# A change to a kernel

A Trainium2 kernel in raw Bass. Each change is traced through the code before it is run; then its result is given, and at the end why.

## The inputs

The reference program's inputs, by name, type and shape:

~~~text
x: float32 [3125, 256]
src: int32 [53125]
dst: int32 [53125]
edge_attr_10: float32 [53125, 10]
edge_attr_4: float32 [53125, 4]
L0_gnn_Wq: float32 [256, 256]
L0_gnn_bq: float32 [256]
L0_gnn_Wk: float32 [256, 256]
L0_gnn_bk: float32 [256]
L0_gnn_Wv: float32 [256, 256]
L0_gnn_bv: float32 [256]
L0_gnn_Ws: float32 [256, 256]
L0_gnn_bs: float32 [256]
L0_mix_Wqkv: float32 [1536, 256]
L0_mix_Wout: float32 [256, 512]
L0_mix_bout: float32 [256]
L0_ffn_gate_w: float32 [256, 8]
L0_ffn_gate_b: float32 [8]
L0_ffn_w1: float32 [8, 256, 1024]
L0_ffn_b1: float32 [8, 1024]
L0_ffn_w2: float32 [8, 1024, 256]
L0_ffn_b2: float32 [8, 256]
L1_gnn_w_00_0: float32 [64, 64]
L1_gnn_w_11_0: float32 [64, 64]
L1_gnn_w_01_1: float32 [64, 64]
L1_gnn_w_10_1: float32 [64, 64]
L1_gnn_fc_w1: float32 [10, 64]
L1_gnn_fc_w2: float32 [64, 1]
L1_mix_Wq: float32 [256, 256]
L1_mix_bq: float32 [256]
L1_mix_Wk: float32 [256, 256]
L1_mix_bk: float32 [256]
L1_mix_Wv: float32 [256, 256]
L1_mix_bv: float32 [256]
L1_mix_Wfc: float32 [256, 256]
L1_mix_bfc: float32 [256]
L1_ffn_W_gat: float32 [256, 16]
L1_ffn_att_src: float32 [4, 4]
L1_ffn_att_dst: float32 [4, 4]
L1_ffn_b_gat: float32 [16]
L1_ffn_ln_gamma: float32 [16]
L1_ffn_ln_beta: float32 [16]
L1_ffn_W1: float32 [4, 256, 512]
L1_ffn_b1: float32 [4, 512]
L1_ffn_W2: float32 [4, 512, 256]
L1_ffn_b2: float32 [4, 256]
L1_ffn_edge_index: int32 [2, 32768]
~~~

## The kernel

This version passes the check below. Parts that the changes do not touch are left out, as marked.

~~~python
import itertools
from contextlib import ExitStack
import concourse.bass as bass
from concourse import mybir
from concourse.bass import ds
F32 = mybir.dt.float32
I32 = mybir.dt.int32
BF = mybir.dt.bfloat16
ALU = mybir.AluOpType
ACT = mybir.ActivationFunctionType
AX = mybir.AxisListType
P = 128
N = 3125
D = 256
NB = (N + P - 1) // P
NPAD = NB * P
LAST = N - (NB - 1) * P
KC = D // P
# ... lines 19 to 33 left out
NH = NB + 1
H2 = 4
assert T1 % U == 0 and T2 % U == 0
B5 = 5
# ... lines 38 to 40 left out
CAP = -(-5 * N // (4 * NE))
SLOTS = NE * CAP
NX = 4
# ... lines 44 to 46 left out
class Chain:
    def __init__(self, eng, sem, base=0):
        self.eng, self.sem, self.base, self.n = eng, sem, base, 0
    def link(self, ins):
        self.n += 1
        ins.then_inc(self.sem, 1)
        self.eng.wait_ge(self.sem, self.base + self.n)
# ... lines 54 to 61 left out
    def sb(self, name, shape, dt=F32):
        return self.stack.enter_context(self.nc.sbuf_tensor(name, shape, dt))
    def ps(self, name, shape, dt=F32):
        return self.stack.enter_context(self.nc.psum_tensor(name, shape, dt))
    def sem(self, name):
        sem = self.nc.alloc_semaphore(name)
        Scope.used.append(sem)
        return sem
# ... lines 70 to 74 left out
def wide(ap, shape):
    return ap.to_broadcast(shape)
# ... lines 77 to 139 left out
        self.link = s.sb(name + "link", [P, 2, groups])
# ... lines 141 to 147 left out
        self.turned = [s.ps(name + f"turned{j}", [P, 512]) for j in range(2)]
        self.wide_end = self.turned[0]
        self.block_dram = nc.dram_tensor(name + "block_of_step", [groups * P], I32, kind="Internal").ap()
        self.flagged, self.blocked, self.loaded, self.cmp_done, self.spread, self.ready, self.got, self.chain, self.flipped, self.bdone = (
            s.sem(name + x) for x in ("flagged", "blocked", "loaded", "cmp_done", "spread", "ready", "got", "chain", "flipped", "bdone"))
# ... lines 153 to 224 left out
        c.link(v.scalar_tensor_tensor(out=cut[:, 5], in0=cut[:, 2], scalar=float(P), in1=cut[:, 4],
                                      op0=ALU.mult, op1=ALU.add))
# ... lines 227 to 246 left out
        c.link(v.scalar_tensor_tensor(out=flags[:, :, :], in0=tmp[:, :, :], scalar=RESET, in1=valid[:, :, :],
                                      op0=ALU.mult, op1=ALU.mult))
# ... lines 249 to 287 left out
        bank = [s.ps(name + f"bank{j}", [P, 4, P]) for j in range(min(J, 8))]
        assert J <= 4
        run = ExpertPass(nc, k, s, name + "x_", x1, xnT)
        chain, turned, masked, summed, across, carried, back, final, expd, gone = (
            s.sem(name + q) for q in ("chain", "turned", "masked", "summed", "across", "carried", "back", "final", "expd", "gone"))
# ... lines 293 to 397 left out
        self.noted, self.chain, self.inverse, self.rooted = (s.sem(name + q) for q in ("noted", "chain", "inverse", "rooted"))
# ... lines 399 to 404 left out
        parts, t, chain, inverse, rooted = self.parts, self.t, self.chain, self.inverse, self.rooted
# ... lines 406 to 475 left out
        bank = [s.ps(f"turn_bank{j}", [P, 512]) for j in range(8)]
        turned, kept = s.sem("turned"), s.sem("kept")
# ... lines 478 to 500 left out
def normed_block(nc, k, act, b, slot, sem):
    nc.scalar.activation(slot, k.X[:, ds(b, 1), :].rearrange("p b d -> p (b d)"), ACT.Identity,
                         bias=k.shift[:, ds(b, 1)], scale=k.rstd[:, ds(b, 1)]).then_inc(sem, 1)
AT_COUNT, AT_CUTS, AT_MARK = 1, 5, 11
def project0(nc, k, pj, q_parts, kv_tab, pairs, e):
    PER = 5
    LASTT = NB // B5 - 1
    with Scope(nc) as s:
        xn = s.sb("p0_xn", [P, B5, D])
        bias = s.sb("p0_bias", [P, 3 * D])
        xT = s.sb("p0_xT", [P, B5, KC, P])
# ... lines 512 to 519 left out
        ps_t = s.ps("p0_t", [P, KC, P])
# ... lines 521 to 524 left out
        normed, turned, kept, ab_done, ab_used, m_done, squared, k_kept, heads, chain, zeroed, centred, dotted = (
# ... lines 526 to 529 left out
        spread, biased = s.sem("p0_spread"), s.sem("p0_biased")
# ... lines 531 to 533 left out
        with nc.Block(no_gpsimd_drain=True) as block:
            @block.scalar
            def _(act):
                act.sem_inc(k_kept, 1)
                def norm(b, j):
                    act.wait_ge(turned, b + 1)
                    normed_block(nc, k, act, b, xn[:, j, :], normed)
                def turn(i, last=False):
                    for j in range(B5):
                        b = i * B5 + j
                        if not (last and j == B5 - 1):
                            norm(b + 1, (j + 1) % B5)
                        act.wait_ge(m_done, b + 1)
                        nc.scalar.activation(sq[:, :, :], ps_m[:, :, :], ACT.Square).then_inc(squared, 1)
                        nc.scalar.activation(kv[:, j, 0:K8, :], ps_m[:, 0:K8, :], ACT.Copy).then_inc(k_kept, 1)
                        act.wait_ge(inverse, b + 1)
                        nc.scalar.activation(st[:, 2, 0:K8], st[:, 1, 0:K8], ACT.Sqrt).then_inc(rooted, 1)
# ... lines 551 to 575 left out
                    def link(n, ins):
                        ins.then_inc(split, 1)
                        pool.wait_ge(split, i * (5 * B5) + (n + 1))
# ... lines 579 to 590 left out
            def _(pe):
                def turned_block(b, j):
                    pe.wait_ge(normed, b + 1)
                    pe.wait_ge(kept, b + 1)
                    for c in range(KC):
                        ins = nc.tensor.transpose(ps_t[:, c, :], xn[:, j, c * P:(c + 1) * P], k.ident[:, :])
                    ins.then_inc(turned, 1)
# ... lines 598 to 603 left out
                def turn(i, last=False):
                    for j in range(B5):
                        b = i * B5 + j
                        pe.wait_ge(kept, b + 2)
                        pe.wait_ge(ab_used, b + 1)
                        for ps, lo, n in ((ps_a, 0, 512), (ps_b, 512, 256)):
                            for c in range(KC):
                                ins = nc.tensor.matmul(ps[:, 0:n], xT[:, j, c, :], pj.Wqkv[:, c, lo:lo + n],
                                                       start=(c == 0), stop=(c == KC - 1))
                        ins.then_inc(ab_done, 1)
                        if not (last and j == B5 - 1):
                            turned_block(b + 1, (j + 1) % B5)
                        pe.wait_ge(k_kept, b + 1)
                        pe.wait_ge(heads, b + 1)
                        for n in range(2):
                            for c in range(KC):
                                ins = nc.tensor.matmul(ps_m[:, 8 * n:8 * n + 8, :].rearrange("p h d -> p (h d)"), xT[:, j, c, :],
                                                       pj.mix_kvT[:, c, n * 512:(n + 1) * 512], start=(c == 0), stop=(c == KC - 1))
                        ins.then_inc(m_done, 1)
                        product((j - 1) % B5)
                        if b == AT_COUNT + 2:
                            steps.widen(pe)
                        if b == AT_MARK + 5:
                            steps.flip(pe)
# ... lines 628 to 644 left out
            def _(dve):
# ... lines 646 to 661 left out
                def keep(b, j):
                    dve.wait_ge(turned, b + B5 + 1)
                    v.tensor_copy(xT[:, j], ps_t[:, :, :]).then_inc(kept, 1)
                def turn(i, first=False, last=False):
                    c = Chain(dve, chain, i * (PER * B5))
                    for j in range(B5):
                        b = i * B5 + j
                        if not first:
                            dve.wait_ge(out[j], i * 16)
                        dve.wait_ge(parted, b + 1)
                        dve.wait_ge(ab_done, b + 1)
                        v.tensor_tensor(qkv[:, j, 0:512], ps_a[:, :], bias[:, 0:512], ALU.add)
                        v.tensor_tensor(qkv[:, j, 512:768], ps_b[:, 0:D], bias[:, 512:768], ALU.add).then_inc(ab_used, 1)
                        if not (last and j == B5 - 1):
                            keep(b + 1, (j + 1) % B5)
                        dve.wait_ge(squared, b + 1)
                        c.link(v.tensor_reduce(st[:, 0], sq[:, :, :], AX.X, ALU.add))
                        c.link(v.tensor_scalar(st[:, 0], st[:, 0], 1.0 / DH, EPS, ALU.mult, ALU.add))
                        c.link(v.reciprocal(st[:, 1], st[:, 0]))
                        c.link(v.tensor_tensor(st[:, 1, 0:K8], st[:, 1, 0:K8], st[:, 1, K8:MH], ALU.mult))
                        dve.sem_inc(inverse, 1)
                        dve.wait_ge(rooted, b + 1)
                        c.link(v.tensor_tensor(kv[:, j, K8:MH, :], ps_m[:, K8:MH, :], wide(st[:, 2, 0:K8].unsqueeze(2), [P, K8, DH]), ALU.mult))
                        dve.sem_inc(heads, 1)
                        if b == AT_COUNT:
                            steps.count(dve)
                        if b == AT_CUTS:
                            steps.cuts_begin(dve)
                        if b == AT_CUTS + 1:
                            steps.cuts_end(dve)
                        if b == AT_MARK:
                            steps.mark_rows(dve)
                        if b == AT_MARK + 1:
                            steps.mark_valid(dve)
                        if b == AT_MARK + 2:
                            steps.mark_flags(dve, 0)
                        if b == AT_MARK + 3:
                            steps.mark_flags(dve, 1)
                        if b == AT_MARK + 6:
                            steps.settle_rows(dve)
                        if b == AT_MARK + 7:
                            steps.settle_holes(dve)
                    assert c.n == PER * B5
# ... lines 705 to 717 left out
def mixer_matrix0(nc, k, pj):
    with Scope(nc) as s:
        ps = [s.ps(f"g0_{q}", [P, 512]) for q in range(6)]
        t = s.sb("g0_t", [P, 4, D])
        ready, done = s.sem("g0_ready"), s.sem("g0_done")
# ... lines 723 to 757 left out
def attention(nc, k, e, q_parts, kv_tab, acc):
# ... lines 759 to 764 left out
    with Scope(nc) as s:
# ... lines 766 to 771 left out
        nothing = s.sb("at_nothing", [P, W], BF)
# ... lines 773 to 776 left out
        link = s.sb("at_link", [H1, 2, 2, B16])
# ... lines 778 to 788 left out
        ps_t = s.ps("at_t", [P, 512])
# ... lines 790 to 806 left out
        with nc.Block(no_gpsimd_drain=True) as block:
# ... lines 808 to 841 left out
            def _(act):
# ... lines 843 to 856 left out
                def first(j):
# ... lines 858 to 862 left out
                    a(first_hot[:, j % 2:j % 2 + 1], hot_n[:, 4 * j % NHOT, 0:1], ACT.Copy).then_inc(firsted, 1)
# ... lines 864 to 910 left out
            def _(pe):
# ... lines 912 to 957 left out
                for j in range(batches + 1):
# ... lines 959 to 970 left out
                    if j < batches:
                        pe.wait_ge(scored, j + 1)
                        pe.wait_ge(diffed, j)
                        nc.tensor.transpose(by_row, score[:, j % 2].rearrange("p t h -> p (t h)"), k.ident[:, :]).then_inc(turned, 1)
                    if j < batches:
# ... lines 976 to 981 left out
                        nc.tensor.matmul(entering, k.head_row[:, :], ends[:, j % 2, :], start=True, stop=True).then_inc(spread, 1)
                        fetch(at + 11)
                        pe.wait_ge(maxed, j + 1)
                        nc.tensor.transpose(by_max, bwd, k.ident[:, :]).then_inc(returned, 1)
# ... lines 986 to 989 left out
            def _(dve):
# ... lines 991 to 1006 left out
                def reduce(S, x):
# ... lines 1008 to 1011 left out
                    v.tensor_reduce(score[:, hh // 4 % 2, x * Q4:(x + 1) * Q4, :],
                                    kv[:, slot(hh), 0:D].rearrange("p u (h d) -> p u h d", d=HD), AX.X, ALU.add).then_inc(reduced, 1)
# ... lines 1014 to 1030 left out
                def rescale(j):
# ... lines 1032 to 1039 left out
                    row = acc[:, ds(b, 1), D:W].rearrange("p a h -> p (a h)")
# ... lines 1041 to 1051 left out
                for j in range(batches + 1):
# ... lines 1053 to 1093 left out
                    if not last:
# ... lines 1095 to 1100 left out
                        dve.sem_inc(linked, 1)
                        multiply(at + 9)
                        dve.wait_ge(spread, j + 1)
                        c.link(v.tensor_tensor(pick[:, :, :], entering.rearrange("p (a t) -> p a t", t=18)[:, :, 0:B16],
                                               wide(k.step_mask[:, :].unsqueeze(1), [P, 2, B16]), ALU.mult))
                        c.link(v.tensor_reduce(enter[:, :], pick[:, :, :], AX.X, ALU.add))
# ... lines 1107 to 1114 left out
                        if j:
                            dve.wait_ge(faded, j)
                            v.scalar_tensor_tensor(out=fade_diag[:, :], in0=wide(fade[:, h:h + 1], [H1, H1]), scalar=-1.0,
                                                   in1=k.ident[0:H1, 0:H1], op0=ALU.add, op1=ALU.mult).then_inc(squared, 1)
                dve.wait_ge(added, duos)
def combine0(nc, k, acc, stats):
    with Scope(nc) as s:
        xn = s.sb("c0_xn", [P, B5, D])
        bias = s.sb("c0_bias", [P, D])
        spread, ready, biased = (s.sem("c0_" + q) for q in ("spread", "ready", "biased"))
        xT = s.sb("c0_xT", [P, B5, KC, P])
        rd = s.sb("c0_rd", [P, NB, H1])
        ps_t = [s.ps(f"c0_t{j}", [P, 512]) for j in range(2)]
        ps_o = [s.ps(f"c0_o{j}", [P, 512]) for j in range(B5)]
        normed, turned, kept, done, chain = (s.sem("c0_" + q) for q in ("normed", "turned", "kept", "done", "chain"))
        HD = D // H1
# ... lines 1131 to 1140 stand in the diff
                for b in range(NB):
                    pool.wait_ge(normed, b + 1)
                    xb = k.X[:, b, :]
                    nc.gpsimd.tensor_tensor(xb, xb, bias[:, :], ALU.add).then_inc(biased, 1)
            @block.tensor
            def _(pe):
                def turned_block(b, j):
                    pe.wait_ge(normed, b + 1)
                    pe.wait_ge(kept, b + (2 if j == 0 else 1))
                    for c in range(KC):
                        ins = nc.tensor.transpose(ps_t[j % 2][:, c * P:(c + 1) * P], xn[:, j, c * P:(c + 1) * P], k.ident[:, :])
                    ins.then_inc(turned, 1)
                def turn(i, last=False):
                    for j in range(B5):
                        b = i * B5 + j
                        if not (last and j == B5 - 1):
                            turned_block(b + 1, (j + 1) % B5)
                        pe.wait_ge(kept, b + 3)
                        for c in range(KC):
                            ins = nc.tensor.matmul(ps_o[j][:, 0:D], xT[:, j, c, :], k.Ws[:, c, :], start=(c == 0), stop=(c == KC - 1))
                        ins.then_inc(done, 1)
                nc.tensor.matmul(ps_o[0][:, 0:D], k.ones[0:1, :], k.bias_s[:, 0:D], start=True, stop=True).then_inc(spread, 1)
                pe.sem_inc(turned, B5)
                pe.wait_ge(ready, 1)
                turned_block(0, 0)
                for i in range(0, NB // B5 - 1):
                    turn(i)
                turn(NB // B5 - 1, last=True)
            @block.vector
            def _(dve):
# ... lines 1171 to 1191 stand in the diff
                        dve.wait_ge(done, b + 1)
# ... lines 1193 to 1202 stand in the diff
        FC = FE // P
        self.nc, self.a = nc, a
        self.space = s.sb("x0_space", [P, 28, U, P], BF)
        flat = self.space[:, :, :, :].rearrange("p i u d -> p (i u d)").bitcast(F32)
        self.w1 = flat[:, 0:2 * KC * FE].rearrange("p (j c f) -> p j c f", j=2, c=KC)
        self.w2 = flat[:, 2 * KC * FE:2 * KC * FE + 2 * FC * D].rearrange("p (j c f) -> p j c f", j=2, c=FC)
        self.b1 = s.sb("x0_b1", [P, 2, FC])
        self.got = [s.sem(f"x0_got{j}") for j in range(2)]
    def load(self, sp, e):
        self.load1(sp, e)
        self.load2(sp, e)
    def load1(self, sp, e):
        a, j = self.a, e % 2
        sp.dma_start(self.w1[:, j], a["L0_ffn_w1"][e].rearrange("(c p) f -> p c f", p=P)).then_inc(self.got[j], 16)
        sp.dma_start(self.b1[:, j], a["L0_ffn_b1"][e].rearrange("(c p) -> p c", p=P), allow_slow_non_contiguous=True).then_inc(self.got[j], 16)
# ... lines 1218 to 1220 left out
def experts0(nc, k, a, x0, buf, out_buf, pairs, pair, place_i):
# ... lines 1222 to 1224 left out
    with Scope(nc) as s:
        b2 = s.sb("x0_b2", [P, 2, D])
        rows = s.sb("x0_rows", [P, 2, len(TC), D])
        xT = s.sb("x0_xT", [P, 2, KC, CAP])
        hid = s.sb("x0_hid", [P, FC, CAP])
        y = s.sb("x0_y", [P, 2, len(TC), D])
        ps_t = [s.ps(f"x0_t{c}", [P, 512]) for c in range(KC)]
        ps_h = [s.ps(f"x0_h{j}", [P, 512]) for j in range(2)]
        ps_y = [s.ps(f"x0_y{j}", [P, 512]) for j in range(2)]
        turned, kept, h_done, h_kept, y_done, y_kept, used = (
            s.sem("x0_" + q) for q in ("turned", "kept", "h_done", "h_kept", "y_done", "y_kept", "used"))
# ... lines 1236 to 1238 left out
        with nc.Block(no_gpsimd_drain=True) as block:
            @block.sync
            def _(sp):
                for i in range(0, NE // 2):
                    for j in range(2):
                        e = i * 2 + j
                        sp.wait_ge(used, e + 1)
                        for c, (o, n) in enumerate(TC):
                            sp.dma_start(rows[0:n, j, c, :], buf[ds(e * CAP + o, n), :]).then_inc(got[j], 16)
# ... lines 1248 to 1251 left out
                        sp.dma_start(b2[:, j, :], wide(a["L0_ffn_b2"][ds(e, 1), :], [P, D])).then_inc(got[j], 16)
# ... lines 1253 to 1265 left out
            def _(pe):
                pe.sem_inc(used, 2)
                def turn_rows(i, e, j):
                    pe.wait_ge(got[j], i * (16 * NL) + 16 * NL)
                    pe.wait_ge(kept, e + 1)
                    for c in range(KC):
                        for q, (o, n) in enumerate(TC):
                            ins = nc.tensor.transpose(ps_t[c][:, o:o + n], rows[0:n, j, q, c * P:(c + 1) * P], k.ident[0:n, 0:n])
                    ins.then_inc(turned, 1)
                def expert(i, j, last=False):
                    e = i * 2 + j
                    pe.wait_ge(kept, e + 2)
                    for f in range(FC):
                        pe.wait_ge(h_kept, e * FC + (f + 1))
                        for c in range(KC):
                            ins = nc.tensor.matmul(ps_h[f % 2][:, 0:CAP], w1[:, j, c, f * P:(f + 1) * P], xT[:, j, c, :],
# ... lines 1282 to 1293 left out
                    pe.sem_inc(used, 1)
# ... lines 1295 to 1301 left out
            def _(act):
                act.sem_inc(h_kept, 2)
                for i in range(0, NE // 2):
                    for j in range(2):
                        e = i * 2 + j
                        for f in range(FC):
                            act.wait_ge(h_done, e * FC + (f + 1))
                            nc.scalar.activation(hid[:, f, :], ps_h[f % 2][:, 0:CAP], ACT.Relu, bias=b1[:, j, f:f + 1]).then_inc(h_kept, 1)
                        act.wait_ge(y_kept, e * len(TC) + (2 + len(TC)))
                        for q, (o, n) in enumerate(TC):
                            act.dma_start(out_buf[ds(e * CAP + o, n), :], y[0:n, j, q, :]).then_inc(out[j], 16)
# ... lines 1313 to 1315 left out
            def _(dve):
                v = nc.vector
                dve.sem_inc(kept, 1)
                dve.sem_inc(y_kept, 2)
                def keep(e, j):
                    dve.wait_ge(turned, e + 1)
                    v.tensor_copy(xT[:, j, 0, :], ps_t[0][:, 0:CAP])
                    v.tensor_copy(xT[:, j, 1, :], ps_t[1][:, 0:CAP]).then_inc(kept, 1)
                def turn(i, first=False, last=False):
                    for j in range(2):
                        e = i * 2 + j
                        if not (last and j == 1):
                            keep(e + 1, 1 - j)
                        if not first:
                            dve.wait_ge(out[j], i * (16 * len(TC)))
                        for q, (o, n) in enumerate(TC):
                            dve.wait_ge(y_done, e * len(TC) + (q + 1))
                            v.tensor_tensor(y[0:n, j, q, :], ps_y[q % 2][0:n, 0:D], b2[0:n, j, :], ALU.add).then_inc(y_kept, 1)
# ... lines 1334 to 1338 left out
def return0(nc, k, out_buf, slot_i, factor, ef, angular, stats, pairs, pair, place_i, x0):
    with Scope(nc) as s:
# ... lines 1341 to 1344 left out
        chain, cleared, added = s.sem("re_chain"), s.sem("re_cleared"), s.sem("re_added")
        got = [s.sem(f"re_got{g}") for g in range(NB // B5)]
        hidden = [ef.h, x0.w2[:, 0].rearrange("p c f -> p (c f)").rearrange("p (t q) -> p t q", q=ef.Q)]
        ps_h, ps_r = ef.banks(s, "re_ef")
# ... lines 1349 to 1403 left out
def sort_and_route(nc, k, edge_index, pairs, pair, place_i, buf, slot_i, factor, ef, x0):
# ... lines 1405 to 1409 left out
    with Scope(nc) as s:
# ... lines 1411 to 1430 left out
        last = s.sb("so_last", [P, NH, 2 * U])
# ... lines 1432 to 1440 left out
        xn, xT = spare[:, 0:2], spare[:, 2:4].rearrange("p x (c t) -> p x c t", t=P)
# ... lines 1442 to 1444 left out
        S = [P, NB, NE]
# ... lines 1446 to 1454 left out
        ps_t = [s.ps(f"so_t{q}", [P, U // 2, P]) for q in range(2)]
        ps_g = [s.ps(f"so_g{h}", [P, 512]) for h in range(2)]
        ps_c = [ps_s[h].rearrange("p u d -> p (u d)")[:, 0:U * NH] for h in range(2)]
        ps_b = ps_t[0].rearrange("p u d -> p (u d)")[:, 0:2 * NH].rearrange("p (a n) -> p a n", a=2)
        got, iotas, chain, cleared, high, hot, counted, kept, tabled, summed, based = (
            s.sem("so_" + q) for q in ("got", "iotas", "chain", "cleared", "high", "hot", "counted", "kept", "tabled", "summed", "based"))
        turned, lowered, alike, ordered, begun, rounded, split, found, picked, ended, placed = (
            s.sem("so_" + q) for q in ("turned", "lowered", "alike", "ordered", "begun", "rounded", "split", "found", "picked", "ended",
                                       "placed"))
        sought, reduced = (s.sem("so_" + q) for q in ("sought", "reduced"))
        normed, turned_x, kept_x, done, taken, spread = (
            s.sem("r0_" + q) for q in ("normed", "turned", "kept", "done", "taken", "spread"))
        asked, exped, chosen, ranked, routed, zeroed, emptied, ready = (
            s.sem("r0_" + q) for q in ("asked", "exped", "chosen", "ranked", "routed", "zeroed", "emptied", "ready"))
# ... lines 1469 to 1472 left out
        with nc.Block(no_gpsimd_drain=True) as block:
            @block.sync
            def _(sp):
# ... lines 1476 to 1493 left out
                for load, first in ((x0.load1, 2 * LENT), (x0.load2, 2 * LENT + 2 * per)):
                    for e in range(2):
                        sp.wait_ge(turned, 2 * (first + (e + 1) * per))
                        load(sp, e)
            @block.gpsimd
            def _(pool):
# ... lines 1500 to 1510 left out
                for i in range(turns):
                    if i < NB:
                        n = P if i < NB - 1 else LAST
                        pool.wait_ge(ready, i + 1)
# ... lines 1515 to 1527 left out
            def _(pe):
                def turn_block(b):
                    pe.wait_ge(normed, b + 1)
# ... lines 1531 to 1535 left out
                def score_block(b):
                    pe.wait_ge(kept_x, b + 1)
                    if b >= 2:
                        pe.wait_ge(taken, b - 1)
                    for x in range(KC):
                        ins = nc.tensor.matmul(ps_g[b % 2][:, 0:NE], xT[:, b % 2, x, :], k.gate[:, x, :], start=(x == 0), stop=(x == KC - 1))
                    ins.then_inc(done, 1)
                nc.tensor.matmul(ps_g[0][:, 0:NE], k.ones[0:1, :], k.gate_b[:, :], start=True, stop=True).then_inc(spread, 1)
                pe.wait_ge(spread, 2)
# ... lines 1545 to 1781 left out
        self.first, self.turns = first, last - first
# ... lines 1783 to 1820 left out
        self.zeroed, self.got_w, self.hid, self.acted, self.radial, self.taken, self.turned_in = (
            s.sem("ef_" + q) for q in ("zeroed", "got_w", "hid", "acted", "radial", "taken", "turned_in"))
# ... lines 1823 to 1892 left out
def gram1(nc, k, x_tab, sums, e, ef, angular, factor, acc, pairs, pair, place_i):
    with Scope(nc) as s:
        xn = s.sb("g1_xn", [P, B5, D + 1])
# ... lines 1896 to 1901 left out
        bank = [s.ps(f"ef_bank{g}", [P, 4, P]) for g in range(G1)]
        by_step, made, faced, copied, emptied = (s.sem("ef_" + q) for q in ("by_step", "made", "faced", "copied", "emptied"))
        normed, used, zeroed, done, moved = (s.sem("g1_" + q) for q in ("normed", "used", "zeroed", "done", "moved"))
# ... lines 1905 to 1907 left out
        with nc.Block(no_gpsimd_drain=True) as block:
# ... lines 1909 to 1923 left out
            def _(sp):
                for i in range(0, NB // B5):
                    for j in range(B5):
                        sp.wait_ge(laid, i * B5 + j + 1)
                        sp.dma_start(x_tab[ds((i * B5 + j) * P, P), :], xp[:, j, :]).then_inc(out[j], 16)
# ... lines 1929 to 1931 left out
            def _(pe):
                pe.sem_inc(used, B5)
# ... lines 1934 to 1936 left out
                for i in range(0, NB // B5):
                    for j in range(B5):
                        pe.wait_ge(normed, i * B5 + j + 1)
# ... lines 1940 to 1949 left out
                pe.sem_inc(done, 1)
# ... lines 1951 to 1955 left out
            def _(dve):
                v = nc.vector
                v.memset(zero[:, :], 0.0).then_inc(zeroed, 1)
                v.memset(xn[:, :, D:D + 1], 1.0).then_inc(zeroed, 1)
                def lay(b):
                    j = b % B5
                    dve.wait_ge(normed, b + 1)
# ... lines 1963 to 1965 left out
                    v.tensor_copy(xp[:, j, 64:D].rearrange("p (m i) -> p m i", m=3),
                                  xn[:, j, 64:D].rearrange("p (i m) -> p m i", m=3)).then_inc(laid, 1)
# ... lines 1968 to 1982 left out
                dve.wait_ge(done, 1)
# ... lines 1984 to 1991 left out
def mixer_matrix1(nc, k, sums, G, g_bias, pairs, pair, place_i):
    HD = 32
    with Scope(nc) as s:
# ... lines 1995 to 2001 left out
        step, ready = s.sem("m1x_step"), s.sem("m1x_ready")
# ... lines 2003 to 2005 left out
        with nc.Block(no_gpsimd_drain=True) as block:
# ... lines 2007 to 2010 left out
            def _(pe):
# ... lines 2012 to 2018 left out
                nc.tensor.matmul(ps[2][0:1, 0:D], n_row[:, :], bv, start=False, stop=True).then_inc(ready, 1)
# ... lines 2020 to 2026 left out
                ins.then_inc(ready, 1)
# ... lines 2028 to 2030 left out
                ins.then_inc(ready, 1)
# ... lines 2032 to 2037 left out
                nc.tensor.matmul(ps[2][0:1, 0:D], k.ones[0:1, 0:1], bfc, start=False, stop=True).then_inc(ready, 1)
            @block.vector
            def _(dve):
# ... lines 2041 to 2046 left out
                dve.wait_ge(ready, 1)
# ... lines 2048 to 2050 left out
                dve.wait_ge(ready, 2)
# ... lines 2052 to 2054 left out
                dve.wait_ge(ready, 3)
                v.tensor_copy(t[:, 0, :], ps[0][:, 0:D])
                v.tensor_copy(t[:, 1, :], ps[1][:, 0:D]).then_inc(step, 1)
                dve.wait_ge(ready, 4)
# ... lines 2059 to 2076 left out
        kept = s.sem("cv_kept")
        freed, built, chain, summed, added, scaled = (s.sem("cv_" + q) for q in ("freed", "built", "chain", "summed", "added", "scaled"))
# ... lines 2079 to 2165 left out
def combine1(nc, k, a, acc, G, g_bias, e2, pairs2, stats):
    M = 64
    with Scope(nc) as s:
        xn = s.sb("c1_xn", [P, B5, D])
        bias = s.sb("c1_bias", [P, D])
        spread, ready, biased = (s.sem("c1_" + q) for q in ("spread", "ready", "biased"))
        ac = s.sb("c1_ac", [P, B5, 512])
        xT = s.sb("c1_xT", [P, B5, KC, P])
# ... lines 2174 to 2176 left out
        ps_t, ps_a, ps_o = ([s.ps(f"c1_{q}{j}", [P, 512]) for j in range(2)] for q in "tao")
        got, cleared, wready, normed, turned, kept, done, chain = (
            s.sem("c1_" + q) for q in ("got", "cleared", "wready", "normed", "turned", "kept", "done", "chain"))
        st = Steps(nc, s, k, "s2_", pairs2, C2, G2, e2)
        names = ("L1_gnn_w_00_0", "L1_gnn_w_10_1", "L1_gnn_w_01_1", "L1_gnn_w_11_0")
        with nc.Block(no_gpsimd_drain=True) as block:
# ... lines 2183 to 2199 left out
            def _(pool):
                pool.wait_ge(ready, 1)
                for b in range(NB):
                    pool.wait_ge(normed, b + 1)
                    xb = k.X[:, b, :]
# ... lines 2205 to 2208 left out
            def _(pe):
                def turned_block(b, j):
                    pe.wait_ge(normed, b + 1)
                    pe.wait_ge(kept, b + (2 if j == 0 else 1))
                    for c in range(KC):
                        nc.tensor.transpose(ps_t[j % 2][:, c * P:(c + 1) * P], xn[:, j, c * P:(c + 1) * P], k.ident[:, :])
                    for c in range(4):
                        ins = nc.tensor.transpose(ps_a[j % 2][:, c * P:(c + 1) * P], ac[:, j, c * P:(c + 1) * P], k.ident[:, :])
                    ins.then_inc(turned, 1)
                def turn(i, last=False):
                    for j in range(B5):
                        b = i * B5 + j
                        if not (last and j == B5 - 1):
                            turned_block(b + 1, (j + 1) % B5)
                        pe.wait_ge(kept, b + 3)
                        pe.wait_ge(chain, b + (2 if j == 0 else 1))
                        for c in range(KC):
                            nc.tensor.matmul(ps_o[j % 2][:, 0:D], xT[:, j, c, :], G[:, c, :], start=(c == 0), stop=False)
                        for c in range(4):
                            ins = nc.tensor.matmul(ps_o[j % 2][:, 0:D], aT[:, j, c, :], w[:, c, :], start=False, stop=(c == 3))
                        ins.then_inc(done, 1)
                nc.tensor.matmul(ps_o[0][:, 0:D], k.ones[0:1, :], g_bias[:, :], start=True, stop=True).then_inc(spread, 1)
                pe.sem_inc(turned, B5)
                pe.wait_ge(ready, 1)
                pe.wait_ge(wready, 1)
                turned_block(0, 0)
                turn(0)
                st.widen(pe)
                turn(1)
                turn(2)
                turn(3)
                st.flip(pe)
                turn(4, last=True)
            @block.vector
            def _(dve):
# ... lines 2244 to 2257 left out
                dve.wait_ge(spread, 1)
                v.tensor_copy(bias[:, :], ps_o[0][:, 0:D]).then_inc(ready, 1)
                dve.sem_inc(kept, 2)
                dve.sem_inc(chain, 2)
                def keep(b, j):
                    dve.wait_ge(turned, b + B5 + 1)
                    v.tensor_copy(xT[:, j], ps_t[j % 2][:, 0:D].rearrange("p (c t) -> p c t", t=P))
                    v.tensor_copy(aT[:, j], ps_a[j % 2][:, :].rearrange("p (c t) -> p c t", t=P)).then_inc(kept, 1)
                def turn(i, last=False):
                    for j in range(B5):
                        b = i * B5 + j
                        xb = k.X[:, ds(b, 1), :].rearrange("p a d -> p (a d)")
                        if not (last and j == B5 - 1):
                            keep(b + 1, (j + 1) % B5)
                        dve.wait_ge(biased, b + 1)
                        dve.wait_ge(done, b + 1)
                        v.tensor_tensor(xb, xb, ps_o[j % 2][:, 0:D], ALU.add).then_inc(chain, 1)
                        if b:
                            dve.wait_ge(chain, b + 2)
                            stats.block(b - 1)
                keep(0, 0)
                st.count(dve)
                turn(0)
                turn(1)
                st.cuts(dve)
                turn(2)
                turn(3)
                st.mark(dve)
                turn(4, last=True)
                st.settle(dve)
                dve.wait_ge(chain, NB + 2)
                stats.block(NB - 1)
                stats.end(dve)
GW = 16 + H2
# ... lines 2292 to 2380 stand in the diff
                    c.link(v.tensor_copy(d_parts[:, :, n + 1, :], as_dst[:, :, :]))
SOFT, SUMS = 2, 3
LATE = SOFT + SUMS
EARLY = NB - LATE
class Experts1:
    def __init__(self, nc, s, a):
        self.nc, self.a = nc, a
        self.w1 = s.sb("x1_w1", [P, NX, KC, FX])
        self.w2 = s.sb("x1_w2", [P, NX, FX // P, D])
        self.b1 = s.sb("x1_b1", [P, NX, FX // P])
        self.b2 = s.sb("x1_b2", [P, NX, D])
        self.late = s.sb("x1_late", [P, LATE, NX, D])
        self.got = s.sem("x1_got")
        self.loads = 16 * (2 * NX + 2)
# ... lines 2395 to 2402 left out
class ExpertPass:
    def __init__(self, nc, k, s, name, x1, xnT):
        self.nc, self.k, self.x1, self.xnT = nc, k, x1, xnT
        self.hid = s.sb(name + "hid", [P, 2, FX // P, P])
        self.ps_h = [s.ps(name + f"h{j}", [P, 512]) for j in range(2)]
# ... lines 2408 to 2410 left out
    def hidden(self, pe, b, n, e):
        if n * NX + e >= 2:
            pe.wait_ge(self.h_kept, n * NX + e - 1)
        for f in range(FX // P):
            for c in range(KC):
                ins = self.nc.tensor.matmul(self.ps_h[e % 2][:, f * P:(f + 1) * P], self.x1.w1[:, e, c, f * P:(f + 1) * P],
                                            self.xnT[:, c, b * P:(b + 1) * P], start=(c == 0), stop=(c == KC - 1))
# ... lines 2418 to 2436 left out
    def activate(self, act, n, e):
# ... lines 2438 to 2440 left out
        for f in range(FX // P):
            ins = self.nc.scalar.activation(self.hid[:, e % 2, f, :], self.ps_h[e % 2][:, f * P:(f + 1) * P], ACT.Gelu,
                                            bias=self.x1.b1[:, e, f:f + 1])
        ins.then_inc(self.h_kept, 1)
    def keep(self, dve, n, e, to):
        dve.wait_ge(self.y_done, n * NX + e + 1)
        self.nc.vector.tensor_tensor(to, self.ps_y[e % 2][:, 0:D], self.x1.b2[:, e, :], ALU.add).then_inc(self.y_taken, 1)
def gate_scores(nc, k, e, h_tab, d_parts, rows, score, x1, xnT, y_tab):
    turns = T2 // U
    RT = 4
    with Scope(nc) as s:
        hg = s.sb("gs_h", [P, RT, U, GW])
        rel_row = s.sb("gs_rel_row", [1, 2, U * P], BF)
        hot = s.sb("gs_hot", [P, 2, U * P], BF)
        t = s.sb("gs_t", [P, U, H2])
        as_dst = s.sb("gs_as_dst", [P, U, H2])
# ... lines 2457 to 2459 left out
        run = ExpertPass(nc, k, s, "gs_x_", x1, xnT)
        stored = [s.sem(f"gs_stored{h}") for h in range(2)]
        freed, spread, hotted, asked, chain, took = (
            s.sem("gs_" + q) for q in ("freed", "spread", "hotted", "asked", "chain", "took"))
# ... lines 2464 to 2468 left out
        with nc.Block(no_gpsimd_drain=True) as block:
# ... lines 2470 to 2497 left out
            def _(sp):
                for i in range(turns):
                    if i >= 2:
                        sp.wait_ge(spread, i - 1)
# ... lines 2502 to 2504 left out
            def _(pe):
                pe.wait_ge(x1.got, x1.loads)
                def spread_row(i):
# ... lines 2508 to 2514 left out
                    ins.then_inc(spread, 1)
# ... lines 2516 to 2532 left out
            def _(dve):
                v = nc.vector
                def mark(i):
                    if i >= turns:
                        return
                    dve.wait_ge(spread, i + 1)
# ... lines 2539 to 2541 left out
                def add(i):
# ... lines 2543 to 2547 left out
                    v.tensor_reduce(as_dst[:, :, :], ps_d[i % 2][:, 0:U * 3 * H2].rearrange("p (u n h) -> p u h n", n=3, h=H2), AX.X, ALU.add).then_inc(chain, 1)
                    dve.wait_ge(chain, i * 3 + 1)
                    v.tensor_tensor(t[:, :, :], hg[:, g, :, 16:GW], as_dst[:, :, :], ALU.add).then_inc(chain, 1)
# ... lines 2551 to 2555 left out
                def keep(n, e):
                    if n >= 2 and e == 0:
                        dve.wait_ge(stored[n % 2], 16 * (n // 2))
                    run.keep(dve, n, e, y[:, n % 2, e, :])
# ... lines 2560 to 2575 left out
def gate_sums(nc, k, e, rows, weight, acc, x1, xnT):
# ... lines 2577 to 2583 left out
    PER = SUMS * 8 / turns
# ... lines 2585 to 2587 left out
    with Scope(nc) as s:
# ... lines 2589 to 2593 left out
        zeroed, cut, left, built, summed, kept, chain = (
            s.sem("gu_" + q) for q in ("zeroed", "cut", "left", "built", "summed", "kept", "chain"))
        def units(i):
            return range(round(PER * i), round(PER * (i + 1)))
        with nc.Block(no_gpsimd_drain=True) as block:
            @block.tensor
            def _(pe):
# ... lines 2601 to 2603 left out
                done = 0
# ... lines 2605 to 2622 left out
            def _(act):
                def slice_off(c, n):
# ... lines 2625 to 2628 left out
                    nc.scalar.activation(part[:, c % 2, :, n, 16:W], weight[:, c * CS:(c + 1) * CS, :], ACT.Copy).then_inc(cut, 1)
# ... lines 2630 to 2637 left out
            def _(dve):
# ... lines 2639 to 2641 left out
                def weigh(c):
                    at = slice(c * CS, (c + 1) * CS)
                    r = rows[:, at, :].rearrange("p t (g d) -> p t g d", d=NX)
                    v.tensor_tensor(r, r, wide(weight[:, at, :].unsqueeze(3), [P, CS, H2, NX]), ALU.mult).then_inc(left, 1)
# ... lines 2646 to 2690 left out
        chain, ask, ans = s.sem("tt_chain"), s.sem("tt_ask"), s.sem("tt_ans")
# ... lines 2692 to 2744 left out
def experts1(nc, k, x1, y, back, y_tab, gates, out):
    order = list(range(EARLY, NB)) + list(range(EARLY))
    by_pe = [x for x in range(NB) if x % 2 == 1]
    done = list(itertools.accumulate(1 if x in by_pe else NX for x in range(NB)))
    DR = 3
    with Scope(nc) as s:
# ... lines 2751 to 2755 left out
        with nc.Block(no_gpsimd_drain=True) as block:
            @block.sync
            def _(sp):
                for x, b in enumerate(order):
                    sp.wait_ge(added, done[x])
# ... lines 2761 to 2804 left out
        self.ident = s.sb("ident", [P, P])
# ... lines 2806 to 2819 left out
        self.X = s.sb("X", [P, NB, D])
# ... lines 2821 to 2829 left out
        self.gat_w = s.sb("gat_w", [P, KC, 16])
# ... lines 2831 to 2848 left out
            self.link_tab = s.nc.dram_tensor(name + "link", [2, groups * P], F32, kind="Internal").ap()
# ... lines 2850 to 2859 left out
def program(nc, a, out):
    with Scope(nc) as s:
# ... lines 2862 to 2867 left out
        h_tab = dram("h_tab", [NPAD, GW])
# ... lines 2869 to 2871 left out
        with Scope(nc) as g:
# ... lines 2873 to 2921 left out
            xnT = g.sb("xnT", [P, KC, NPAD])
            row_cols = g.sb("row_cols", [P, 80])
# ... lines 2924 to 2974 left out
~~~

## The check

Each version is built for the chip and then run in the instruction-level simulator with its race detector on. The run must end, and the outputs must be finite and agree with the reference within bounds. A version can fail by a data race, a semaphore race, a deadlock, NaN or inf, wrong values, a read of memory that it has not written, or a refusal by the build. The simulator fills memory that was never written with NaN and refuses most reads of bytes that still belong to an earlier tile.

## Change 1, to the kernel above

~~~diff
--- before.py
+++ after.py
@@ -1131,10 +1131,18 @@
         with nc.Block(no_gpsimd_drain=True) as block:
             @block.scalar
             def _(act):
-                for i in range(0, NB // B5):
-                    for j in range(B5):
-                        act.wait_ge(turned, i * B5 + j + 1)
-                        normed_block(nc, k, act, i * B5 + j, xn[:, j, :], normed)
+                act.sem_inc(kept, 2)
+                def norm(b):
+                    if b < NB:
+                        act.wait_ge(turned, b + 1)
+                        normed_block(nc, k, act, b, xn[:, b % B5, :], normed)
+                norm(0)
+                for b in range(NB):
+                    norm(b + 1)
+                    act.wait_ge(turned, b + B5 + 1)
+                    if b >= B5:
+                        act.wait_ge(done, b - B5 + 1)
+                    nc.scalar.activation(xT[:, b % B5], ps_t[b % B5 % 2][:, 0:D].rearrange("p (c t) -> p c t", t=P), ACT.Copy).then_inc(kept, 1)
             @block.gpsimd
             def _(pool):
                 pool.wait_ge(ready, 1)
@@ -1171,21 +1179,15 @@
                 v = nc.vector
                 dve.wait_ge(spread, 1)
                 v.tensor_copy(bias[:, :], ps_o[0][:, 0:D]).then_inc(ready, 1)
-                dve.sem_inc(kept, 2)
                 c = Chain(dve, chain)
                 c.link(v.tensor_scalar(rd[:, :, :], acc[:, 0:NB, D:D + H1], 1e-30, None, ALU.max))
                 c.link(v.reciprocal(rd[:, :, :], rd[:, :, :]))
-                def keep(b, j):
-                    dve.wait_ge(turned, b + B5 + 1)
-                    v.tensor_copy(xT[:, j], ps_t[j % 2][:, 0:D].rearrange("p (c t) -> p c t", t=P)).then_inc(kept, 1)
-                def turn(i, last=False):
+                def turn(i):
                     c = Chain(dve, chain, i * (3 * B5) + 2)
                     for j in range(B5):
                         b = i * B5 + j
                         xb = k.X[:, ds(b, 1), :].rearrange("p a d -> p (a d)")
                         ab = acc[:, ds(b, 1), 0:D].rearrange("p a (g d) -> p (a g) d", d=HD)
-                        if not (last and j == B5 - 1):
-                            keep(b + 1, (j + 1) % B5)
                         c.link(v.tensor_tensor(ab, ab, wide(rd[:, ds(b, 1), :].rearrange("p a g -> p (a g)").unsqueeze(2), [P, H1, HD]), ALU.mult))
                         dve.wait_ge(biased, b + 1)
                         c.link(v.tensor_tensor(xb, xb, acc[:, ds(b, 1), 0:D].rearrange("p a d -> p (a d)"), ALU.add))
@@ -1193,10 +1195,8 @@
                         c.link(v.tensor_tensor(xb, xb, ps_o[j][:, 0:D], ALU.add))
                         stats.block(b)
                     assert c.n == 3 * B5
-                keep(0, 0)
-                for i in range(0, NB // B5 - 1):
+                for i in range(0, NB // B5):
                     turn(i)
-                turn(NB // B5 - 1, last=True)
                 stats.end(dve)
 class Experts0:
     def __init__(self, nc, s, a):
@@ -2292,89 +2292,86 @@
 def gate_rows(nc, k, h_tab, d_parts, xnT, row_cols, x1):
     with Scope(nc) as s:
         xn = s.sb("gr_xn", [P, B5, D])
-        xT = s.sb("gr_xT", [P, B5, KC, P])
-        h = s.sb("gr_h", [P, B5, GW + H2])
+        w = s.sb("gr_w", [P, KC, GW + H2])
+        h = s.sb("gr_h", [P, B5, GW])
         as_dst = s.sb("gr_as_dst", [P, NB, H2])
-        pr = s.sb("gr_pr", [P, 2, 16])
+        pr = s.sb("gr_pr", [P, 2, KC, 16])
         ps_t = [s.ps(f"gr_t{j}", [P, 512]) for j in range(2)]
         ps_h = [s.ps(f"gr_ps_h{j}", [P, 512]) for j in range(B5)]
         ps_c = s.ps("gr_c", [P, 80])
-        normed, turned, kept, done, ready, chain, spread = (
-            s.sem("gr_" + q) for q in ("normed", "turned", "kept", "done", "ready", "chain", "spread"))
+        normed, turned, kept, done, ready, taken, chain, spread = (
+            s.sem("gr_" + q) for q in ("normed", "turned", "kept", "done", "ready", "taken", "chain", "spread"))
         out = [s.sem(f"gr_out{j}") for j in range(B5)]
-        PER = 4
         with nc.Block(no_gpsimd_drain=True) as block:
             @block.scalar
             def _(act):
-                for i in range(0, NB // B5):
-                    for j in range(B5):
-                        act.wait_ge(turned, i * B5 + j + 1)
-                        normed_block(nc, k, act, i * B5 + j, xn[:, j, :], normed)
+                def norm(b):
+                    if b < NB:
+                        act.wait_ge(turned, b + 1)
+                        normed_block(nc, k, act, b, xn[:, b % B5, :], normed)
+                norm(0)
+                for b in range(NB):
+                    norm(b + 1)
+                    act.wait_ge(turned, b + B5 + 1)
+                    nc.scalar.activation(xnT[:, :, b * P:(b + 1) * P], ps_t[b % 2][:, 0:D].rearrange("p (c t) -> p c t", t=P),
+                                         ACT.Copy).then_inc(kept, 1)
             @block.sync
             def _(sp):
                 for i in range(0, NB // B5):
                     for j in range(B5):
                         sp.wait_ge(ready, i * B5 + j + 1)
-                        sp.dma_start(h_tab[ds((i * B5 + j) * P, P), :], h[:, j, 0:GW]).then_inc(out[j], 16)
+                        sp.dma_start(h_tab[ds((i * B5 + j) * P, P), :], h[:, j, :]).then_inc(out[j], 16)
                     x1.load(sp, i)
                 for j in range(B5):
                     sp.wait_ge(out[j], 16 * (NB // B5))
             @block.tensor
             def _(pe):
                 nc.tensor.matmul(ps_c[:, :], k.ones[0:1, :], k.gat_rows[:, :], start=True, stop=True).then_inc(spread, 1)
-                def turned_block(b, j):
+                def turned_block(b):
+                    if b >= NB:
+                        return
                     pe.wait_ge(normed, b + 1)
-                    pe.wait_ge(kept, 2 * b + (4 if j == 0 else 2))
+                    if b >= 2:
+                        pe.wait_ge(kept, b - 1)
                     for c in range(KC):
-                        ins = nc.tensor.transpose(ps_t[j % 2][:, c * P:(c + 1) * P], xn[:, j, c * P:(c + 1) * P], k.ident[:, :])
+                        ins = nc.tensor.transpose(ps_t[b % 2][:, c * P:(c + 1) * P], xn[:, b % B5, c * P:(c + 1) * P], k.ident[:, :])
                     ins.then_inc(turned, 1)
-                def turn(i, last=False):
-                    for j in range(B5):
-                        b = i * B5 + j
-                        if not (last and j == B5 - 1):
-                            turned_block(b + 1, (j + 1) % B5)
-                        pe.wait_ge(kept, 2 * b + 5)
-                        for c in range(KC):
-                            ins = nc.tensor.matmul(ps_h[j][:, 0:16], xT[:, j, c, :], k.gat_w[:, c, :], start=(c == 0), stop=(c == KC - 1))
-                        ins.then_inc(done, 1)
                 pe.sem_inc(turned, B5)
-                turned_block(0, 0)
-                for i in range(0, NB // B5 - 1):
-                    turn(i)
-                turn(NB // B5 - 1, last=True)
+                turned_block(0)
+                turned_block(1)
+                for b in range(NB):
+                    turned_block(b + 2)
+                    pe.wait_ge(kept, b + 1)
+                    if b == 0:
+                        pe.wait_ge(chain, 4)
+                    if b >= B5:
+                        pe.wait_ge(taken, b - B5 + 1)
+                    for c in range(KC):
+                        ins = nc.tensor.matmul(ps_h[b % B5][:, 0:GW + H2], xnT[:, c, b * P:(b + 1) * P], w[:, c, :], start=(c == 0),
+                                               stop=(c == KC - 1))
+                    ins.then_inc(done, 1)
             @block.vector
             def _(dve):
                 v = nc.vector
-                dve.sem_inc(kept, 4)
+                c = Chain(dve, chain)
                 dve.wait_ge(spread, 1)
-                v.tensor_copy(row_cols[:, :], ps_c[:, :]).then_inc(chain, 1)
-                dve.wait_ge(chain, 1)
-                def keep(b, j):
-                    dve.wait_ge(turned, b + B5 + 1)
-                    v.tensor_copy(xT[:, j], ps_t[j % 2][:, 0:D].rearrange("p (c t) -> p c t", t=P)).then_inc(kept, 1)
-                    v.tensor_copy(xnT[:, :, ds(b * P, P)], ps_t[j % 2][:, 0:D].rearrange("p (c t) -> p c t", t=P)).then_inc(kept, 1)
-                def turn(i, first=False, last=False):
-                    c = Chain(dve, chain, i * (PER * B5) + 1)
-                    for j in range(B5):
-                        b = i * B5 + j
-                        if not (last and j == B5 - 1):
-                            keep(b + 1, (j + 1) % B5)
-                        if not first:
-                            dve.wait_ge(out[j], i * 16)
-                        dve.wait_ge(done, b + 1)
-                        c.link(v.tensor_copy(h[:, j, 0:16], ps_h[j][:, 0:16]))
-                        v.tensor_tensor(pr[:, 0], h[:, j, 0:16], row_cols[:, 0:16], ALU.mult)
-                        c.link(v.tensor_tensor(pr[:, 1], h[:, j, 0:16], row_cols[:, 16:32], ALU.mult))
-                        c.link(v.tensor_reduce(h[:, j, 16:24], pr[:, :, :].rearrange("p a (h e) -> p (a h) e", e=NX), AX.X, ALU.add))
-                        dve.sem_inc(ready, 1)
-                        c.link(v.tensor_copy(as_dst[:, ds(b, 1), :].rearrange("p a h -> p (a h)"), h[:, j, GW:GW + H2]))
-                    assert c.n == PER * B5
-                keep(0, 0)
-                turn(0, first=True)
-                for i in range(1, NB // B5 - 1):
-                    turn(i)
-                turn(NB // B5 - 1, last=True)
-                c = Chain(dve, chain, NB * PER + 1)
+                c.link(v.tensor_copy(row_cols[:, :], ps_c[:, :]))
+                v.tensor_copy(w[:, :, 0:16], k.gat_w[:, :, :])
+                for x in range(2):
+                    ins = v.tensor_tensor(pr[:, x], k.gat_w[:, :, :], wide(row_cols[:, x * 16:(x + 1) * 16].unsqueeze(1), [P, KC, 16]), ALU.mult)
+                c.link(ins)
+                for x in range(2):
+                    ins = v.tensor_reduce(w[:, :, 16 + x * H2:16 + (x + 1) * H2], pr[:, x].rearrange("p c (h e) -> p c h e", e=NX), AX.X, ALU.add)
+                    ins.then_inc(chain, 1)
+                c.n += 2
+                for b in range(NB):
+                    j = b % B5
+                    if b >= B5:
+                        dve.wait_ge(out[j], b // B5 * 16)
+                    dve.wait_ge(done, b + 1)
+                    v.tensor_copy(h[:, j, :], ps_h[j][:, 0:GW]).then_inc(ready, 1)
+                    v.tensor_copy(as_dst[:, b, :], ps_h[j][:, GW:GW + H2]).then_inc(taken, 1)
+                dve.wait_ge(taken, NB)
                 c.link(v.tensor_copy(d_parts[:, :, 0, :], as_dst[:, :, :]))
                 for n in range(2):
                     c.link(v.tensor_tensor(as_dst[:, :, :], as_dst[:, :, :], d_parts[:, :, n, :], ALU.subtract))
~~~

### Trace

1. The diff in order.
   - combine0 scalar: ACT adds 2 to `kept`, normalises one block ahead into `xn[:, b % B5]`, and copies `ps_t[b % B5 % 2]` to `xT[:, b % B5]`, incrementing `kept`.
   - combine0 vector: `sem_inc(kept, 2)`, `keep` and its calls go. The chain arithmetic, the reads of `ps_o[j]` and `stats` remain.
   - gate_rows buffers: `xT` goes, `w` [P, 2, 24] comes, `h` narrows to 20 columns, `pr` becomes [P, 2, KC, 16], and semaphore `taken` is new.
   - gate_rows scalar: the same look-ahead, copying `ps_t[b % 2]` straight to `xnT`.
   - gate_rows sync: the stored slice becomes all of `h[:, j, :]`.
   - gate_rows tensor: transposes run two blocks ahead, and a 24-column matmul goes into `ps_h[b % B5]` with waits on `kept`, `chain` and `taken`.
   - gate_rows vector: it builds `w`, then makes two copies out of `ps_h[j]` per block.

2. combine0 start, by hand. N = 3125, so NB = 25. ACT sets `kept` to 2, and PE sets `turned` to 5 by `pe.sem_inc(turned, B5)`. ACT `norm(0)` waits `turned` >= 1, `norm(1)` waits >= 2, then the copy of block 0 waits >= 6. PE `turned_block(0, 0)` needs `normed` 1 and `kept` 2, both reachable, and `turned` reaches 6. ACT copies, giving `kept` 3. PE has done `turned_block(1, 1)` (`normed` 2, `kept` 2) and then waits `kept` >= 3 for matmul 0. The order moves forward.

3. Does the bank pair `ps_t` stay safe? Block 4 uses bank 0, and so does block 5 (j = 0). `turned_block(5, 0)` waits `kept` >= 7, which is copies 0 to 4 done. Block 6 (bank 1) waits `kept` >= 7, and its predecessor on that bank is block 3. Both are covered by `pe.wait_ge(kept, b + (2 if j == 0 else 1))`.

4. Slots of `xT` and `xn`. Copy 5 overwrites `xT[:, 0]`, read by matmul 0; `act.wait_ge(done, b - B5 + 1)` asks for `done` >= 1, so that reuse is ordered. `norm(5)` waits `turned` >= 6, so transpose 0 has finished reading `xn[:, 0]`. At the last trip, b = 24, `norm(25)` does nothing, `turned` >= 30 is the total 5 + 25, and matmul 24 waits `kept` >= 27, which is 2 + 25.

5. Waits that leave with the removed DVE block. `keep` took `turned` on DVE, and, less visibly, its `kept` increment was issued in DVE's program order. In the old code `keep(5, 0)` stood in the trip of block 4, after every `c.link` of block 0. Each link makes DVE wait on `chain` for completion, the one around `v.tensor_tensor(xb, xb, ps_o[j][:, 0:D], ALU.add)` included. So `kept` reaching 8 formerly meant that DVE had finished reading `ps_o[0]` for block 0. What carries that fact now?

6. Test on block 5. PE writes `ps_o[0][:, 0:D]` again, with c = 0 opening the accumulation. Its only direct gate is `pe.wait_ge(kept, b + 3)`, here 8. The eighth `kept` is ACT's copy of block 5. That copy waits `turned` >= 11 (PE's transpose 5) and `done` >= 1 (PE's matmul 0 finished). Transpose 5 waits `normed` >= 6, from ACT, and `kept` >= 7, from ACT. `normed` on ACT waits only `turned`. Before the loop, PE waits `ready` >= 1 once, which covers only DVE's bias read.

7. Could Pool bring DVE back into the cycle? Pool waits `normed` and increments `biased`, which only DVE waits on. Nothing in PE's or ACT's block waits on `biased` or `chain`, and both blocks are printed whole. `done` tells DVE that the sum is written; no semaphore tells PE that DVE has read it.

8. Consequence. DVE's read of `ps_o[0]` for block 0 and PE's matmul of block 5 into the same bank and partitions have no ordering path. The same holds for every b from 0 to 19 against b + 5. PE is free to run far ahead: ACT and PE can complete all 25 blocks while DVE is still at its `rd` set-up, and DVE has three linked operations plus `stats.block` per block. On content, DVE could add block 5's product into block 0's row. On hardware, the Trainium skill's PSUM page says that two engines on one bank and quadrant at once are not arbitrated but raise a collision error, with wrong data. This is a finding: a write after read with no order.

9. `k.X` in combine0. Pool changes block b only after `normed` b + 1, and DVE follows `biased`. ACT's look-ahead reads only blocks not yet normalised, which Pool and DVE have not touched. That part is ordered.

10. gate_rows, `w`. `chain` goes 1 (`row_cols`), 2 (second `pr` product), then two reductions bring it to 4. `c.n += 2` agrees. PE's `pe.wait_ge(chain, 4)` covers the whole of `w`, because the 16-column copy precedes these on DVE's FIFO queue. Reduce shapes are [P, 2, 4, 4] to [P, 2, 4] twice, filling columns 16 to 24. Folding the row products into the weight keeps the same linear result up to rounding.

11. gate_rows reuse. `ps_h[b % B5]` is guarded by `pe.wait_ge(taken, b - B5 + 1)`: block 5 needs `taken` 1, whose copy comes after the `h` copy on DVE. So here the DVE reader does signal PE, unlike in combine0. `ps_t[b % 2]`: block 2 waits `kept` 1, block 3 waits 2. `h[:, j]` waits `out[j]` >= 16 at b = 5. PSUM totals 2 + 5 + 1 = 8 banks, which fits. ACT's PSUM read and SBUF write is legal, and `xnT` is written before each matmul by `kept` >= b + 1.

12. Weighing. No build refusal or deadlock appears in the printed lines, and gate_rows traces clean. The fault in combine0 is an absent edge, present on every schedule as an unordered pair, and it is met before gate_rows. Wrong values could follow from it, but the race detector should report the access pair first. The forecast is a data race on `ps_o[j]` between DVE's add and PE's matmul five blocks later.

Verdict before the run: it fails with a data race (chance of passing: 4 in 100).

### Result

The version failed with a data race.

~~~text
PsumBankConflict: PSUM bank conflict (core 0): PE WRITE(c0_o0) and the earlier DVE READ(c0_o0) both use PSUM bank 2, partitions 0-31, and nothing orders them: the earlier instruction is DVE instruction #1439 and engine PE is only synchronized with DVE instructions through #1434.
Prior Instruction I-26521 : DVE TensorTensor wait:S[c0_done]>=1 out=[dt.float32@X_set:[[6400, 128], [1, 256]]] in=[dt.float32@X_set:[[6400, 128], [1, 256]], dt.float32@c0_o0_set:[[512, 128], [1, 256]]] op=AluOpType.add  update:S[c0_chain]++1
Current Instruction I-26376 :  PE Matmult wait:S[c0_kept]>=8 out=[dt.float32@c0_o0_set:[[512, 128], [1, 256]]] in=[dt.float32@Ws_set:[[512, 128], [1, 256]], dt.float32@c0_xT_set:[[1280, 128], [1, 128]]] start_tensor_calc=True stop_tensor_calc=False tile_size=(128, 128) tile_position=(0, 0) 
~~~

## Trying a fix

Step 8 found it: DVE's read of `c0_o0` with `c0_done` >= 1 is block 0, and PE's write gated by `c0_kept` >= 8 is block 5. PE must wait for the add's own increment, `chain` 2 + 3(b - 4), directly before that matmul.

~~~diff
--- before.py
+++ after.py
@@ -1165,4 +1165,6 @@
                             turned_block(b + 1, (j + 1) % B5)
                         pe.wait_ge(kept, b + 3)
+                        if b >= B5:
+                            pe.wait_ge(chain, 3 * (b - B5 + 1) + 2)
                         for c in range(KC):
                             ins = nc.tensor.matmul(ps_o[j][:, 0:D], xT[:, j, c, :], k.Ws[:, c, :], start=(c == 0), stop=(c == KC - 1))
~~~

For block 5 the wait is `chain` >= 5: two set-up links plus three of block 0, the last being the add that reads `ps_o[0]`. Block 24 waits 62, the count after block 19. DVE reaches each through `done` and `biased` of earlier blocks, so no cycle forms. No buffer is added. The remaining risk is a second fault in `gate_rows`, never reached before, though its counts and banks agree on a recount. Chance of passing: 88 in 100.

The patched version passed the check.

The run confirms the patched wait and finds no second fault in `gate_rows`; the patched version was not run on a chip. The patch cures the fault and keeps the whole change. It gives up only PE running more than five blocks ahead of DVE's adds. "PE must wait", "directly before that matmul", is too narrow: the same wait in ACT's copy of block b would order the matmul through `kept`.

## Why change 1 failed

The rule is the PSUM page's in the Trainium skill: software must order two engines' accesses to one bank and quadrant. Before the change, DVE's program order protected the pair: `keep(5, 0)` raised `kept` only after every link of block 0. A chip would be exposed too: that page says an overlap raises `PSUM_COLLISION` and gives wrong data, and an early overwrite would feed block 5's product to block 0 (not run).

The trace in hindsight. The forecast was right. Steps 5 to 8 decided it: they noticed that `kept` had carried DVE's progress and named the exact pair that the message prints.

Steps 2 to 4 and 9 to 11 named no fault in the handshakes on `ps_t`, `xT`, `xn`, `k.X`, `w`, `ps_h` and `h`; the patched version keeps those lines unchanged, and the check raised nothing there. Step 10's cover of the 16-column copy leans on DVE's queue order; a simulator pass does not settle that on the chip.

To carry over. When work that raises a semaphore moves from one engine to another, list what else that semaphore proved by program order on the old engine. Then check that each reused bank or buffer still has an ordering path from its last reader to the next write, for example by a direct wait or through another engine's semaphore. For `ps_o` the patch made that path with a wait on `chain`.
